# A change to a kernel

A Trainium2 kernel in raw Bass. Each change is traced through the code before it is run; then its result is given, and at the end why.

## The inputs

From the reference program:

~~~python
kernel_name = 'mk_cond_resid_d1_seqx_r2_3a38c0'
_drawn_inputs = setup_inputs
def setup_inputs(seed: int=0):
    np.random.seed(seed)
    _w = jnp.asarray
    def _rec_inputs():
        import jax
        import jax.numpy as jnp
        _rk = jax.random.key(seed)
        x = -0.0003929 + 0.9999 * jax.random.normal(jax.random.fold_in(_rk, 1), (8, 1024, 512), jnp.float32)
        _lenS = 1024 - jax.random.randint(jax.random.fold_in(_rk, 7), (8,), 0, max(1, 1024 // 4) + 1, jnp.int32)
        _lenS2 = 1024 - jax.random.randint(jax.random.fold_in(_rk, 8), (8,), 0, max(1, 1024 // 4) + 1, jnp.int32)
        itok_BxS_2_50255 = jax.random.randint(jax.random.fold_in(_rk, 11), (8, 1024), 2, 25128, jnp.int32)
        cond_1024 = -0.00920427 + 1.00102 * jax.random.normal(jax.random.fold_in(_rk, 12), (8, 512), jnp.float32)
        return (x, itok_BxS_2_50255, cond_1024)
    x, itok_BxS_2_50255, cond_1024 = _rec_inputs()
    def _L0_cond_setup():
        import jax, jax.numpy as jnp
        import numpy as np
        HASH_PRIME = 5099
        MIN_CAPACITY = 4
        key = jax.random.key(seed)
        ks = jax.random.split(key, 8)
        B, T, D, F, E = (8, 1024, 512, 1024, 16)
        return {'x': jax.random.normal(ks[0], (B, T, D), dtype=jnp.float32), 'token_ids': jax.random.randint(ks[1], (B, T), 0, 50257, dtype=jnp.int32), 'shift_state': jax.random.normal(ks[2], (B, D), dtype=jnp.float32), 'time_maa_k': jax.random.uniform(ks[3], (D,), dtype=jnp.float32), 'time_maa_r': jax.random.uniform(ks[4], (D,), dtype=jnp.float32), 'w_recept': jax.random.normal(ks[5], (D, D), dtype=jnp.float32) * 0.02, 'w_key': jax.random.normal(ks[6], (E, D, F), dtype=jnp.float32) * 0.02, 'w_value': jax.random.normal(ks[7], (E, F, D), dtype=jnp.float32) * 0.02}
    _L0_cond_all = _L0_cond_setup()
    _L0_cond_in = {k: v for k, v in _L0_cond_all.items() if k in ('time_maa_k', 'time_maa_r', 'w_recept', 'w_key', 'w_value')}
    del _L0_cond_all
    return {'x': x, 'itok_BxS_2_50255': itok_BxS_2_50255, 'cond_1024': cond_1024, 'L0_cond_time_maa_k': _L0_cond_in['time_maa_k'], 'L0_cond_time_maa_r': _L0_cond_in['time_maa_r'], 'L0_cond_w_recept': _L0_cond_in['w_recept'], 'L0_cond_w_key': _L0_cond_in['w_key'], 'L0_cond_w_value': _L0_cond_in['w_value']}
def setup_inputs(seed=0):
    import zlib
    import numpy as np
    out = dict(_drawn_inputs(seed))
    spreads = {}
    factors = {'cond_1024': 8.0, 'L0_cond_time_maa_r': 8.0, 'L0_cond_w_recept': 6.101}
    for name, (base, spread) in spreads.items():
        noise = np.random.default_rng([zlib.crc32(name.encode()), seed]).standard_normal(out[name].shape)
        drawn = base * np.exp(spread * noise) if base else spread * noise
        out[name] = jnp.asarray(drawn.astype(out[name].dtype))
    for name, factor in factors.items():
        out[name] = (out[name] * factor).astype(out[name].dtype)
    return out
~~~

## The kernel

This version passes the check below. Parts that the changes do not touch are left out, as marked.

~~~python
from contextlib import ExitStack
import concourse.bass as bass
from concourse import mybir
F32 = mybir.dt.float32
F32R = mybir.dt.float32r
BF16 = mybir.dt.bfloat16
I32 = mybir.dt.int32
ALU = mybir.AluOpType
ACT = mybir.ActivationFunctionType
AX_X = mybir.AxisListType.X
HASH_PRIME = 5099
P = 128
RAW_SLOTS = 3
H_SLOTS = 3
MIX_SLOTS = 3
def moe_token_shift(nc, xs, ids, maa_k, maa_r, w_recept, w_key, w_value, out):
    B, T = ids.shape
    E, D, F = w_key.shape
    N = B * T
    C = N // E
    J = N // P
    ST = C // P
# ... lines 23 to 32 stand in the diff
        def psum(name):
# ... lines 34 to 40 stand in the diff
        row_cur = sb("row_cur", [P, A], I32)
        row_prev = sb("row_prev", [P, A], I32)
        row_out = sb("row_out", [P, A], I32)
# ... lines 44 to 53 stand in the diff
        mix = sb("mix", [P, MIX_SLOTS, C], F32)
        xk_hi = sb("xk_hi", [P, KD, C], F32R)
        xk_lo = sb("xk_lo", [P, KD, C], F32R)
        xr_hi = sb("xr_hi", [P, KD, C], F32R)
        xr_lo = sb("xr_lo", [P, KD, C], F32R)
        hid = sb("hid", [P, H_SLOTS, C], F32)
# ... lines 60 to 127 stand in the diff
        s_raw = [sem(f"s_raw{i}") for i in range(RAW_SLOTS)]
        s_cur = [[sem(f"s_cur{b}{t}") for t in range(ST)] for b in range(2)]
# ... lines 130 to 141 stand in the diff
        s_whi = sem("s_whi")
        s_wlo = sem("s_wlo")
        s_dx = sem("s_dx")
        s_T = sem("s_T")
        s_xT = sem("s_xT")
        s_mix = sem("s_mix")
        s_xhi = sem("s_xhi")
        s_xlo = sem("s_xlo")
        s_R = sem("s_R")
        s_gate = sem("s_gate")
        s_U = sem("s_U")
        s_relu = sem("s_relu")
        s_sq = sem("s_sq")
        s_hhi = sem("s_hhi")
        s_hlo = sem("s_hlo")
        s_D = sem("s_D")
        s_y = sem("s_y")
        s_res = sem("s_res")
        wr_raw = raw[:, 0:2, :].rearrange("p s (h d) -> p (s h) d", d=D)
        block = ctx.enter_context(nc.Block())
        @block.sync
        def _(sp):
            sp.dma_start(id_i, ids.rearrange("b (q j) -> (b q) j", j=J)).then_inc(s_ids, 16)
# ... lines 165 to 170 left out
            value = w_value.rearrange("e (c i p) d -> e c p i d", p=P, i=FPC)
            for n in range(E * NCH):
                e, c = divmod(n, NCH)
                if n < 2:
                    sp.wait_ge(s_wrT, KD)
                if n >= RAW_SLOTS:
                    sp.wait_ge(s_wlo, n - RAW_SLOTS + 1)
                slot = raw[:, n % RAW_SLOTS, :]
                if c < KD:
                    sp.dma_start(slot, key[e, c]).then_inc(s_raw[n % RAW_SLOTS], 16)
                else:
                    sp.dma_start(slot.rearrange("p (i d) -> p i d", i=FPC),
# ... lines 183 to 242 stand in the diff
        def weight_dst(n, key, value):
            c = n % NCH
            return key[:, c, :] if c < KD else value[:, (c - KD) * FPC:(c - KD + 1) * FPC, :].rearrange(
                "p i d -> p (i d)")
        @block.scalar
        def _(act):
# ... lines 249 to 259 stand in the diff
                act.copy(xT[:, n % 2, :], tx[n % 2][:, :]).then_inc(s_xT, 1)
            def split_mix(e, k):
                for i, hi in enumerate((xr_hi, xk_hi)):
                    v = (e * KD + k) * 2 + i
                    act.wait_ge(s_mix, v + 1)
                    act.copy(hi[:, k, :], mix[:, v % MIX_SLOTS, :]).then_inc(s_xhi, 1)
            def relu(n):
                act.wait_ge(s_U, n + 1)
                if n >= H_SLOTS:
                    act.wait_ge(s_hlo, n - H_SLOTS + 1)
                act.activation(hid[:, n % H_SLOTS, :], acc[n % 4][:, :], ACT.Relu).then_inc(s_relu, 1)
            def split_hidden(n):
                act.wait_ge(s_sq, n + 1)
                act.copy(h_hi[:, n % KF, :], hid[:, n % H_SLOTS, :]).then_inc(s_hhi, 1)
            def sigmoid(e, t):
                act.wait_ge(s_R, e * ST + t + 1)
# ... lines 276 to 301 stand in the diff
                    relu(n)
                    if m > 0:
                        split_hidden(n - 1)
                    if m < NCH - KD:
# ... lines 306 to 382 stand in the diff
                                  wr_hi[:, k, :].bitcast(F32), ALU.subtract).then_inc(s_wrlo, 1)
            def split_weight(n):
# ... lines 385 to 390 stand in the diff
                dve.tensor_tensor(dxrow[:, t, :], dxrow[:, t, :], xrow[:, e % 2, t, :],
                                  ALU.subtract).then_inc(s_dx, 1)
            def mix_sum(e, k, i):
                n = e * KD + k
                v = 2 * n + i
                if i == 0:
                    dve.wait_ge(s_xT, n + 1)
                if v >= MIX_SLOTS:
                    dve.wait_ge(s_xlo, v - MIX_SLOTS + 1)
                dve.scalar_tensor_tensor(mix[:, v % MIX_SLOTS, :], td[n % 2][:, :],
                                         (maar, maak)[i][:, k:k + 1], xT[:, n % 2, :],
                                         ALU.mult, ALU.add).then_inc(s_mix, 1)
            def split_mix(e, k, i):
                v = (e * KD + k) * 2 + i
                dve.wait_ge(s_xhi, v + 1)
                dve.tensor_tensor((xr_lo, xk_lo)[i][:, k, :], mix[:, v % MIX_SLOTS, :],
                                  (xr_hi, xk_hi)[i][:, k, :].bitcast(F32), ALU.subtract).then_inc(s_xlo, 1)
            def square(n):
                dve.wait_ge(s_relu, n + 1)
                h = hid[:, n % H_SLOTS, :]
                dve.tensor_tensor(h, h, h, ALU.mult).then_inc(s_sq, 1)
            def split_hidden(n):
                dve.wait_ge(s_hhi, n + 1)
                dve.tensor_tensor(h_lo[:, n % KF, :], hid[:, n % H_SLOTS, :],
                                  h_hi[:, n % KF, :].bitcast(F32), ALU.subtract).then_inc(s_hlo, 1)
            def result(e, t):
                n = e * ST + t
                dve.wait_ge(s_D, n + 1)
                dve.scalar_tensor_tensor(gate[:, t, :], acc[t][:, :], mask[:, n:n + 1], gate[:, t, :],
                                         ALU.mult, ALU.mult).then_inc(s_y, 1)
# ... lines 421 to 448 stand in the diff
                    square(n)
                    if m > 0:
# ... lines 451 to 476 stand in the diff
                for k in range(KD):
                    bank = (tx[0], td[0], tx[1], td[1])[k]
                    for r in range(KD):
# ... lines 480 to 498 stand in the diff
                pe.matmul(bank[:, :], hi, m_lo, start=False, stop=False)
                return pe.matmul(bank[:, :], lo, m_hi, start=False, stop=last)
            def receptance(e, t):
                if e > 0:
                    pe.wait_ge(s_y, (e - 1) * ST + t + 1)
                for k in range(KD):
                    if t == 0:
                        pe.wait_ge(s_xlo, (e * KD + k) * 2 + 1)
                    rows = slice(t * P, (t + 1) * P)
                    mm = triple(acc[t], xr_hi[:, k, rows], xr_lo[:, k, rows], wr_hi[:, k, :], wr_lo[:, k, :],
                                k == 0, k == KD - 1)
                mm.then_inc(s_R, 1)
            def up(e, m):
                n = e * KF + m
                if m < ST:
                    pe.wait_ge(s_gate, e * ST + m + 1)
                else:
                    pe.wait_ge(s_relu, n - 3)
                cols = slice(m * P, (m + 1) * P)
                for k in range(KD):
                    if m == 0:
                        pe.wait_ge(s_wlo, e * NCH + k + 1)
                        pe.wait_ge(s_xlo, (e * KD + k) * 2 + 2)
# ... lines 522 to 528 stand in the diff
                    if t == 0:
                        if k % FPC == 0:
                            pe.wait_ge(s_wlo, e * NCH + KD + k // FPC + 1)
# ... lines 532 to 550 stand in the diff
            for t in range(ST):
                receptance(0, t)
# ... lines 553 to 569 stand in the diff
    from concourse import mybir as _mybir
    from concourse.bass_utils import run_bass_kernel_spmd as _run
    x = _np.asarray(inputs["x"])
    cond = _np.asarray(inputs["cond_1024"])
    B, T, D = x.shape
    arrays = {
        "xs": _np.concatenate([cond[:, None, :], x], axis=1).reshape(B * (T + 1), D),
        "token_ids": _np.ascontiguousarray(inputs["itok_BxS_2_50255"]),
        "time_maa_k": _np.ascontiguousarray(inputs["L0_cond_time_maa_k"]),
        "time_maa_r": _np.ascontiguousarray(inputs["L0_cond_time_maa_r"]),
        "w_recept": _np.ascontiguousarray(inputs["L0_cond_w_recept"]),
        "w_key": _np.ascontiguousarray(inputs["L0_cond_w_key"]),
# ... lines 582 to 584 left out
    args = [nc.dram_tensor(name, a.shape, _mybir.dt.from_np(a.dtype), kind="ExternalInput").ap()
            for name, a in arrays.items()]
    out = nc.dram_tensor("out", (B * T, D), _mybir.dt.float32, kind="ExternalOutput").ap()
    moe_token_shift(nc, *args, out)
    r = _run(nc, [arrays], core_ids=[0])
    return r.results[0]["out"].reshape(B, T, D)
~~~

## The check

Each version is built for the chip and then run in the instruction-level simulator with its race detector on. The run must end, and the outputs must be finite and agree with the reference within bounds. A version can fail by a data race, a semaphore race, a deadlock, NaN or inf, wrong values, a read of memory that it has not written, or a refusal by the build. The simulator fills memory that was never written with NaN and refuses most reads of bytes that still belong to an earlier tile. The race detector takes semaphore waits and drains, with what follows from them, as order. Queue order serves between TensorE's matmuls and transposes, except in the row-tile case below; on another engine it does not order a compute instruction's write after an earlier compute instruction's read, whatever the distance. It also counts as data races, when nothing orders them, two engines on one PSUM bank and 32-partition quadrant, reads included; two matmuls from different row tiles of one tiling mode into one bank and quadrant; and two Pool instructions in which different Q7 cores both read or both write the same 16 partitions, the cores being counted from each operand's start partition. A wait on an engine's compute instruction covers its earlier compute instructions. Most reads of SBUF or PSUM bytes last written under another tensor's name are refused, padding included.

## Change 1, to the kernel above

~~~diff
--- before.py
+++ after.py
@@ -23,10 +23,13 @@
     A = N // P
     KD, KF = D // P, F // P
     assert E & (E - 1) == 0 and E * C == N and T & (T - 1) == 0 and T % J == 0
-    assert D == 512 and F % P == 0 and ST == KD == 4 and KF == 8
+    assert D == 512 and F == 2 * D and ST == KD == 4 and KF == 8
+    unhash = pow(HASH_PRIME, -1, E)
     CHUNK = F
     FPC = CHUNK // D
     NCH = KD + KF // FPC
+    N_CONST = 7
+    ROUTE_TOTALS, ROUTE_DROPS = 7, 22
     with ExitStack() as ctx:
         def sb(name, shape, dt):
             return ctx.enter_context(nc.sbuf_tensor(name, shape, dt))
@@ -34,7 +37,7 @@
             return ctx.enter_context(nc.psum_tensor(name, [P, 512], F32))
         def sem(name):
             return ctx.enter_context(nc.semaphore(name))
-        ident = sb("ident", [P, P], F32)
+        ident = sb("ident", [P, P], F32R)
         maak = sb("maak", [P, KD], F32)
         maar = sb("maar", [P, KD], F32)
         mask = sb("mask", [P, A], F32)
@@ -44,10 +47,52 @@
         wr_hi = sb("wr_hi", [P, KD, D], F32R)
         wr_lo = sb("wr_lo", [P, KD, D], F32R)
         raw = sb("raw", [P, RAW_SLOTS, CHUNK], F32)
+        with ExitStack() as routing:
+            def rt(name, shape, dt=F32):
+                return routing.enter_context(nc.sbuf_tensor(name, shape, dt))
+            identf = rt("identf", [P, P])
+            residue = rt("residue", [P, E, J], I32)
+            residue_b = rt("residue_b", [P, E, J], BF16)
+            segment = rt("segment", [P, E, J], BF16)
+            onehot = rt("onehot", [P, E, J], BF16)
+            cum = rt("cum", [P, E, J])
+            prod = rt("prod", [P, E, J])
+            tri = rt("tri", [P, P], BF16)
+            ones = rt("ones", [P, P], BF16)
+            totals = rt("totals", [P, E], BF16)
+            drop_total = rt("drop_total", [P, 1], BF16)
+            index_b = rt("index_b", [P, P, J], BF16)
+            index_j = rt("index_j", [P, J], BF16)
+            oh_b = rt("oh_b", [P, P, J], BF16)
+            oh_a = rt("oh_a", [P, A, J], BF16)
+            oh_aw = rt("oh_aw", [P, 2, A, J], BF16)
+            b_b = rt("b_b", [P, J], BF16)
+            a_b = rt("a_b", [P, J], BF16)
+            wide = {name: rt(name, [P, J], dt) for name, dt in (
+                ("id_i", I32), ("id_low", I32), ("id_low_b", BF16), ("e_i", I32), ("e_f", F32),
+                ("slot_keep", F32), ("within", F32), ("keep", F32), ("drop", F32), ("drop_cum", F32),
+                ("drop_rank", F32), ("slot_drop", F32), ("slot_diff", F32), ("slot_i", I32),
+                ("b_i", I32), ("a_i", I32), ("ones_j", F32))}
+            slot_base = rt("slot_base", [P, E])
+            off = rt("off", [P, E])
+            filled = rt("filled", [P, E])
+            empty = rt("empty", [P, E])
+            empty_incl = rt("empty_incl", [P, E])
+            empty_excl = rt("empty_excl", [P, E])
+            lane = rt("lane", [P, 1])
+            slot_pos = rt("slot_pos", [P, ST])
+            tok_j = rt("tok_j", [P, A])
+            tok_f = rt("tok_f", [P, A])
+            tok_i = rt("tok_i", [P, A], I32)
+            batch_i = rt("batch_i", [P, A], I32)
+            batch_f = rt("batch_f", [P, A])
+        id_i = wide["id_i"][:, :]
         wk_hi = sb("wk_hi", [P, KD, F], F32R)
         wk_lo = sb("wk_lo", [P, KD, F], F32R)
         wv_hi = sb("wv_hi", [P, KF, D], F32R)
         wv_lo = sb("wv_lo", [P, KF, D], F32R)
+        rows_hi = wk_hi[:, :, :].rearrange("p t (i d) -> p t i d", i=2)
+        rows_lo = wk_lo[:, :, :].rearrange("p t (i d) -> p t i d", i=2)
         xrow = sb("xrow", [P, 2, ST, D], F32)
         dxrow = sb("dxrow", [P, ST, D], F32)
         xT = sb("xT", [P, 2, C], F32)
@@ -60,68 +105,12 @@
         h_hi = sb("h_hi", [P, KF, C], F32R)
         h_lo = sb("h_lo", [P, KF, C], F32R)
         gate = sb("gate", [P, ST, D], F32)
-        xflat = xrow[:, :, :, :].rearrange("p a t d -> p (a t d)")
-        onehot = xflat[:, 0:E * J].rearrange("p (e j) -> p e j", e=E)
-        cum = xflat[:, E * J:2 * E * J].rearrange("p (e j) -> p e j", e=E)
-        prod = xflat[:, 2 * E * J:3 * E * J].rearrange("p (e j) -> p e j", e=E)
-        keepmask = xflat[:, 3 * E * J:4 * E * J].rearrange("p (e j) -> p e j", e=E)
-        small = gate[:, :, :].rearrange("p t d -> p (t d)")
-        cursor = [0]
-        def scratch(n, dt=F32):
-            at = cursor[0]
-            cursor[0] += n
-            v = small[:, at:at + n]
-            return v if dt == F32 else v.bitcast(dt)
-        id_i = scratch(J, I32)
-        e_i = scratch(J, I32)
-        e_f = scratch(J)
-        slot_keep = scratch(J)
-        within = scratch(J)
-        keep = scratch(J)
-        drop = scratch(J)
-        drop_cum = scratch(J)
-        drop_rank = scratch(J)
-        slot_drop = scratch(J)
-        slot_diff = scratch(J)
-        slot_f = scratch(J)
-        slot_i = scratch(J, I32)
-        b_i = scratch(J, I32)
-        a_i = scratch(J, I32)
-        b_f = scratch(J)
-        a_f = scratch(J)
-        iota_e = scratch(E)
-        slot_base = scratch(E)
-        off = scratch(E)
-        filled = scratch(E)
-        empty = scratch(E)
-        empty_incl = scratch(E)
-        empty_excl = scratch(E)
-        ones_j = scratch(J)
-        lane = scratch(1)
-        slot_pos = scratch(ST)
-        tok_j = scratch(A)
-        tok_f = scratch(A)
-        tok_i = scratch(A, I32)
-        batch_i = scratch(A, I32)
-        batch_f = scratch(A)
-        assert cursor[0] <= ST * D
-        bfs = dxrow[:, :, :].rearrange("p t d -> p (t d)").bitcast(BF16)
-        tri = bfs[:, 512:512 + P]
-        ones = bfs[:, 640:640 + P]
-        totals = bfs[:, 768:768 + E]
-        drop_total = bfs[:, 784:786]
-        iota_row = bfs[:, 800:800 + P]
-        OHS = 8
-        oh_b = mix[:, :, :].rearrange("p s c -> p (s c)").bitcast(BF16)[:, 0:OHS * P].rearrange(
-            "p (s b) -> p s b", s=OHS)
-        oh_a = hid[:, :, :].rearrange("p s c -> p (s c)").bitcast(BF16)[:, 0:OHS * 2 * A].rearrange(
-            "p (s h a) -> p s h a", s=OHS, h=2)
         acc = [psum(f"acc{i}") for i in range(4)]
         tx = [psum(f"tx{i}") for i in range(2)]
         td = [psum(f"td{i}") for i in range(2)]
         count_ps = acc[0]
         drop_ps = acc[1]
-        inv_ps = acc[2]
+        inv_ps = (acc[2], acc[3])
         s_ids = sem("s_ids")
         s_maa = sem("s_maa")
         s_wrec = [sem(f"s_wrec{k}") for k in range(KD)]
@@ -130,12 +119,17 @@
         s_prev = [sem(f"s_prev{t}") for t in range(ST)]
         s_scat = [[sem(f"s_scat{b}{t}") for t in range(ST)] for b in range(2)]
         s_zero = sem("s_zero")
+        s_table = sem("s_table")
         s_const = sem("s_const")
+        s_index = sem("s_index")
         s_route = sem("s_route")
         s_count = sem("s_count")
         s_oh = sem("s_oh")
         s_inv = sem("s_inv")
         s_rows = sem("s_rows")
+        s_ident = sem("s_ident")
+        s_rhi = sem("s_rhi")
+        s_rlo = sem("s_rlo")
         s_wrT = sem("s_wrT")
         s_wrhi = sem("s_wrhi")
         s_wrlo = sem("s_wrlo")
@@ -183,60 +177,70 @@
                                  value[e, c - KD]).then_inc(s_raw[n % RAW_SLOTS], 16)
         @block.gpsimd
         def _(pool):
-            pool.memset(ident[:, :], 0.0).then_inc(s_zero, 1)
-            pool.memset(tri, 1.0).then_inc(s_zero, 1)
-            pool.memset(ones, 1.0).then_inc(s_const, 1)
-            pool.memset(ones_j, 1.0).then_inc(s_const, 1)
-            pool.memset(keepmask, 1.0).then_inc(s_zero, 1)
-            pool.iota(iota_e, [[1, E]], base=0, channel_multiplier=0,
-                      allow_small_or_imprecise_dtypes=True).then_inc(s_const, 1)
-            pool.iota(slot_base, [[C, E]], base=-1, channel_multiplier=0,
-                      allow_small_or_imprecise_dtypes=True).then_inc(s_const, 1)
-            pool.iota(iota_row, [[1, P]], base=0, channel_multiplier=0,
-                      allow_small_or_imprecise_dtypes=True).then_inc(s_const, 1)
-            pool.iota(lane, [[0, 1]], base=0, channel_multiplier=1,
-                      allow_small_or_imprecise_dtypes=True).then_inc(s_const, 1)
-            pool.iota(slot_pos, [[P, ST]], base=0, channel_multiplier=1,
-                      allow_small_or_imprecise_dtypes=True).then_inc(s_const, 1)
+            small_ints = {"allow_small_or_imprecise_dtypes": True}
+            pool.iota(residue[:, :, :], [[unhash, E], [0, J]], base=0,
+                      channel_multiplier=0).then_inc(s_table, 1)
+            pool.memset(segment[:, :, :], 1.0).then_inc(s_zero, 1)
+            pool.wait_ge(s_zero, 1)
+            pool.memset(segment[:, :, 0:1], 0.0).then_inc(s_table, 1)
+            pool.memset(tri[:, :], 1.0).then_inc(s_zero, 1)
+            pool.memset(ones[:, :], 1.0).then_inc(s_const, 1)
+            pool.memset(identf[:, :], 0.0).then_inc(s_zero, 1)
+            pool.wait_ge(s_zero, 2)
+            pool.affine_select(out=tri[:, :], in_=tri[:, :], compare_op=ALU.is_gt, fill=0.0,
+                               base=0, pattern=[[1, P]], channel_multiplier=-1).then_inc(s_const, 1)
+            pool.iota(slot_base[:, :], [[C, E]], base=-1, channel_multiplier=0,
+                      **small_ints).then_inc(s_const, 1)
+            pool.memset(wide["ones_j"][:, :], 1.0).then_inc(s_const, 1)
+            pool.iota(lane[:, :], [[0, 1]], base=0, channel_multiplier=1,
+                      **small_ints).then_inc(s_const, 1)
+            pool.iota(slot_pos[:, :], [[P, ST]], base=0, channel_multiplier=1,
+                      **small_ints).then_inc(s_const, 1)
             pool.wait_ge(s_zero, 3)
-            pool.affine_select(out=ident[:, :], in_=ident[:, :], compare_op=ALU.not_equal, fill=1.0,
+            pool.affine_select(out=identf[:, :], in_=identf[:, :], compare_op=ALU.not_equal, fill=1.0,
                                base=0, pattern=[[-1, P]], channel_multiplier=1).then_inc(s_const, 1)
-            pool.affine_select(out=tri, in_=tri, compare_op=ALU.is_gt, fill=0.0,
-                               base=0, pattern=[[1, P]], channel_multiplier=-1).then_inc(s_const, 1)
-            pool.memset(keepmask[:, :, 0:1], 0.0).then_inc(s_const, 1)
+            pool.iota(index_j[:, :], [[1, J]], base=0, channel_multiplier=0,
+                      **small_ints).then_inc(s_index, 1)
+            pool.iota(index_b[:, :, :], [[1, P], [0, J]], base=0, channel_multiplier=0,
+                      **small_ints).then_inc(s_index, 1)
             def gather(e, t, rows, dst, s):
                 a = e * ST + t
                 pool.indirect_dma_start(dst, None, xs,
                                         bass.IndirectOffsetOnAxis(rows[:, a:a + 1], 0)).then_inc(s, 16)
-            def gather_prev(e):
+            def gather_prev(e, t):
                 if e > 0:
-                    pool.wait_ge(s_T, KD * e)
-                for t in range(ST):
-                    gather(e, t, row_prev, dxrow[:, t, :], s_prev[t])
-            def gather_cur(e):
-                for t in range(ST):
-                    if e >= 2:
-                        pool.wait_ge(s_scat[e % 2][t], 16 * (e // 2))
-                    gather(e, t, row_cur, xrow[:, e % 2, t, :], s_cur[e % 2][t])
+                    pool.wait_ge(s_rlo, 2 * (ST * (e - 1) + t + 1))
+                gather(e, t, row_prev, dxrow[:, t, :], s_prev[t])
+            def gather_cur(e, t):
+                if e >= 2:
+                    pool.wait_ge(s_scat[e % 2][t], 16 * (e // 2))
+                gather(e, t, row_cur, xrow[:, e % 2, t, :], s_cur[e % 2][t])
             def scatter(e, t):
                 a = e * ST + t
                 pool.wait_ge(s_res, e * ST + t + 1)
                 pool.indirect_dma_start(out, bass.IndirectOffsetOnAxis(row_out[:, a:a + 1], 0),
                                         xrow[:, e % 2, t, :], None).then_inc(s_scat[e % 2][t], 16)
             pool.wait_ge(s_rows, 1)
-            gather_prev(0)
-            gather_cur(0)
-            gather_cur(1)
-            gather_prev(1)
+            for t in range(ST):
+                gather_cur(0, t)
+                gather_prev(0, t)
+            pool.wait_ge(s_rows, 2)
+            for t in range(ST):
+                gather_cur(1, t)
+            for t in range(ST):
+                gather_prev(1, t)
             for e in range(E):
+                more = e + 2 < E
                 scatter(e, 0)
                 scatter(e, 1)
-                if e + 2 < E:
-                    gather_prev(e + 2)
                 scatter(e, 2)
+                if more:
+                    for t in range(ST):
+                        gather_prev(e + 2, t)
                 scatter(e, 3)
-                if e + 2 < E:
-                    gather_cur(e + 2)
+                if more:
+                    for t in range(ST):
+                        gather_cur(e + 2, t)
             for b in range(2):
                 for t in range(ST):
                     pool.wait_ge(s_scat[b][t], 16 * (E // 2))
@@ -249,11 +253,18 @@
             def split_weight(n):
                 e, c = divmod(n, NCH)
                 act.wait_ge(s_raw[n % RAW_SLOTS], 16 * (n // RAW_SLOTS + 1))
-                if e > 0 and c == 0:
-                    act.wait_ge(s_U, KF * e)
+                if c == 0:
+                    act.wait_ge(s_T, KD * (e + 1))
                 if e > 0 and c == KD:
                     act.wait_ge(s_D, ST * e)
                 act.copy(weight_dst(n, wk_hi, wv_hi), raw[:, n % RAW_SLOTS, :]).then_inc(s_whi, 1)
+            def split_rows(e):
+                if e > 0:
+                    act.wait_ge(s_U, KF * e)
+                for t in range(ST):
+                    act.wait_ge(s_dx, e * ST + t + 1)
+                    act.copy(rows_hi[:, t, 0, :], xrow[:, e % 2, t, :]).then_inc(s_rhi, 1)
+                    act.copy(rows_hi[:, t, 1, :], dxrow[:, t, :]).then_inc(s_rhi, 1)
             def copy_xT(e, k):
                 n = e * KD + k
                 act.wait_ge(s_T, n + 1)
@@ -276,26 +287,21 @@
                 if e > 0:
                     act.wait_ge(s_res, (e - 1) * ST + t + 1)
                 act.activation(gate[:, t, :], acc[t][:, :], ACT.Sigmoid).then_inc(s_gate, 1)
+            act.wait_ge(s_const, N_CONST)
+            act.copy(ident[:, :], identf[:, :]).then_inc(s_ident, 1)
             for k in range(KD):
                 act.wait_ge(s_wrT, k + 1)
                 act.copy(wr_hi[:, k, :], (tx[0], td[0], tx[1], td[1])[k][:, :]).then_inc(s_wrhi, 1)
-            for c in range(RAW_SLOTS):
-                split_weight(c)
-            def mixes(e, weights):
-                copy_xT(e, 0)
-                copy_xT(e, 1)
-                split_mix(e, 0)
-                split_mix(e, 1)
-                for k in (2, 3):
-                    if weights:
-                        split_weight(weights.pop(0))
+            def mixes(e):
+                split_rows(e)
+                for k in range(KD):
                     copy_xT(e, k)
                     split_mix(e, k)
-                for n in weights:
-                    split_weight(n)
+                for c in range(KD):
+                    split_weight(e * NCH + c)
                 for t in range(ST):
                     sigmoid(e, t)
-            mixes(0, [RAW_SLOTS])
+            mixes(0)
             for e in range(E):
                 for m in range(KF):
                     n = e * KF + m
@@ -306,77 +312,104 @@
                         split_weight(e * NCH + KD + m)
                 split_hidden(n)
                 if e + 1 < E:
-                    mixes(e + 1, [(e + 1) * NCH + c for c in range(KD)])
+                    mixes(e + 1)
         @block.vector
         def _(dve):
             steps = [0]
-            def step(ins):
+            v = {name: t[:, :] for name, t in wide.items()}
+            def step(ins, read_next=True):
                 steps[0] += 1
                 ins.then_inc(s_route, 1)
-                dve.wait_ge(s_route, steps[0])
-            def over_j(v):
-                return v.unsqueeze(2).to_broadcast([P, E, J])
-            def over_e(v):
-                return v.unsqueeze(1).to_broadcast([P, E, J])
+                if read_next:
+                    dve.wait_ge(s_route, steps[0])
+            def over_j(w):
+                return w[:, :].unsqueeze(2).to_broadcast([P, w.shape[1], J])
+            def over(w, n):
+                return w.unsqueeze(1).to_broadcast([P, n, J])
+            dve.wait_ge(s_table, 2)
+            step(dve.tensor_scalar(residue[:, :, :], residue[:, :, :], E - 1, None, ALU.bitwise_and))
+            step(dve.tensor_copy(residue_b[:, :, :], residue[:, :, :]), False)
             dve.wait_ge(s_ids, 16)
-            step(dve.tensor_scalar(e_i, id_i, E - 1, None, ALU.bitwise_and))
-            step(dve.tensor_scalar(e_i, e_i, HASH_PRIME % E, None, ALU.mult))
-            step(dve.tensor_scalar(e_i, e_i, E - 1, None, ALU.bitwise_and))
-            step(dve.tensor_copy(e_f, e_i))
-            dve.wait_ge(s_const, 10)
-            step(dve.tensor_tensor(onehot, over_e(e_f), over_j(iota_e), ALU.is_equal))
-            step(dve.tensor_tensor_scan(cum.rearrange("p e j -> p (e j)"),
-                                        keepmask.rearrange("p e j -> p (e j)"),
-                                        onehot.rearrange("p e j -> p (e j)"), 0.0, ALU.mult, ALU.add))
-            step(dve.tensor_copy(totals, cum[:, :, J - 1]))
+            step(dve.tensor_scalar(v["id_low"], v["id_i"], E - 1, None, ALU.bitwise_and))
+            step(dve.tensor_copy(v["id_low_b"], v["id_low"]))
+            step(dve.tensor_tensor(onehot[:, :, :], over(v["id_low_b"], E), residue_b[:, :, :],
+                                   ALU.is_equal))
+            step(dve.tensor_tensor_scan(cum[:, :, :].rearrange("p e j -> p (e j)"),
+                                        segment[:, :, :].rearrange("p e j -> p (e j)"),
+                                        onehot[:, :, :].rearrange("p e j -> p (e j)"), 0.0,
+                                        ALU.mult, ALU.add))
+            step(dve.tensor_copy(totals[:, :], cum[:, :, J - 1]), False)
+            assert steps[0] == ROUTE_TOTALS
+            step(dve.tensor_scalar(v["e_i"], v["id_low"], HASH_PRIME % E, None, ALU.mult))
+            step(dve.tensor_scalar(v["e_i"], v["e_i"], E - 1, None, ALU.bitwise_and))
+            step(dve.tensor_copy(v["e_f"], v["e_i"]), False)
+            dve.wait_ge(s_const, N_CONST)
             dve.wait_ge(s_count, 1)
-            step(dve.tensor_tensor(off, count_ps[:, 0:E], slot_base, ALU.add))
-            step(dve.tensor_tensor(cum, cum, over_j(off), ALU.add))
-            step(dve.tensor_tensor(prod, cum, onehot, ALU.mult))
-            step(dve.tensor_reduce(slot_keep, prod.rearrange("p e j -> p j e"), AX_X, ALU.add))
-            step(dve.scalar_tensor_tensor(within, e_f, -float(C), slot_keep, ALU.mult, ALU.add))
-            step(dve.tensor_scalar(keep, within, float(C), None, ALU.is_lt))
-            step(dve.tensor_scalar(drop, within, float(C), None, ALU.is_ge))
-            step(dve.tensor_tensor_scan(drop_cum, ones_j, drop, 0.0, ALU.mult, ALU.add))
-            step(dve.tensor_copy(drop_total[:, 0:1], drop_cum[:, J - 1:J]))
-            step(dve.tensor_scalar(filled, count_ps[:, E:2 * E], float(C), None, ALU.min))
-            step(dve.tensor_scalar(empty, filled, -1.0, float(C), ALU.mult, ALU.add))
-            step(dve.tensor_tensor_scan(empty_incl, ones_j[:, 0:E], empty, 0.0, ALU.mult, ALU.add))
-            step(dve.tensor_tensor(empty_excl, empty_incl, empty, ALU.subtract))
+            step(dve.tensor_tensor(off[:, :], count_ps[:, 0:E], slot_base[:, :], ALU.add), False)
+            step(dve.tensor_scalar(filled[:, :], count_ps[:, E:2 * E], float(C), None, ALU.min))
+            step(dve.tensor_tensor(cum[:, :, :], cum[:, :, :], over_j(off), ALU.add), False)
+            step(dve.tensor_scalar(empty[:, :], filled[:, :], -1.0, float(C), ALU.mult, ALU.add))
+            step(dve.tensor_tensor(prod[:, :, :], cum[:, :, :], onehot[:, :, :], ALU.mult), False)
+            step(dve.tensor_tensor_scan(empty_incl[:, :], v["ones_j"][:, 0:E], empty[:, :], 0.0,
+                                        ALU.mult, ALU.add))
+            step(dve.tensor_reduce(v["slot_keep"], prod[:, :, :].rearrange("p e j -> p j e"), AX_X,
+                                   ALU.add), False)
+            step(dve.tensor_tensor(empty_excl[:, :], empty_incl[:, :], empty[:, :], ALU.subtract))
+            step(dve.scalar_tensor_tensor(v["within"], v["e_f"], -float(C), v["slot_keep"],
+                                          ALU.mult, ALU.add))
+            step(dve.tensor_scalar(v["drop"], v["within"], float(C), None, ALU.is_ge))
+            step(dve.tensor_tensor_scan(v["drop_cum"], v["ones_j"], v["drop"], 0.0, ALU.mult, ALU.add))
+            step(dve.tensor_copy(drop_total[:, :], v["drop_cum"][:, J - 1:J]), False)
+            assert steps[0] == ROUTE_DROPS
+            step(dve.tensor_scalar(v["keep"], v["within"], float(C), None, ALU.is_lt), False)
             dve.wait_ge(s_count, 2)
-            step(dve.tensor_scalar(drop_rank, drop_cum, drop_ps[:, 0:1], -1.0, ALU.add, ALU.add))
-            step(dve.tensor_tensor(prod, over_e(drop_rank), over_j(empty_excl), ALU.is_ge))
-            step(dve.tensor_tensor(prod, prod, over_j(filled), ALU.mult))
-            step(dve.tensor_reduce(slot_drop, prod.rearrange("p e j -> p j e"), AX_X, ALU.add))
-            step(dve.tensor_tensor(slot_drop, slot_drop, drop_rank, ALU.add))
-            step(dve.tensor_tensor(slot_diff, slot_keep, slot_drop, ALU.subtract))
-            step(dve.tensor_tensor(slot_diff, slot_diff, keep, ALU.mult))
-            step(dve.tensor_tensor(slot_f, slot_diff, slot_drop, ALU.add))
-            step(dve.tensor_copy(slot_i, slot_f))
-            step(dve.tensor_scalar(b_i, slot_i, P - 1, None, ALU.bitwise_and))
-            step(dve.tensor_scalar(a_i, slot_i, P.bit_length() - 1, None, ALU.logical_shift_right))
-            step(dve.tensor_copy(b_f, b_i))
-            step(dve.tensor_copy(a_f, a_i))
-            for j in range(J):
-                if j >= OHS:
-                    dve.wait_ge(s_inv, j - OHS + 1)
-                dve.tensor_scalar(oh_b[:, j % OHS, :], iota_row, b_f[:, j:j + 1], None, ALU.is_equal)
-                dve.tensor_scalar(oh_a[:, j % OHS, 0, :], iota_row[:, 0:A], a_f[:, j:j + 1], lane,
-                                  ALU.is_equal, ALU.mult)
-                dve.tensor_scalar(oh_a[:, j % OHS, 1, :], iota_row[:, 0:A], a_f[:, j:j + 1], float(j),
-                                  ALU.is_equal, ALU.mult).then_inc(s_oh, 1)
-            dve.wait_ge(s_inv, J)
-            step(dve.tensor_copy(tok_j, inv_ps[:, A:2 * A]))
-            step(dve.scalar_tensor_tensor(tok_f, inv_ps[:, 0:A], float(J), tok_j, ALU.mult, ALU.add))
-            step(dve.tensor_copy(tok_i, tok_f))
-            step(dve.tensor_scalar(batch_i, tok_i, T.bit_length() - 1, None, ALU.logical_shift_right))
-            step(dve.tensor_copy(batch_f, batch_i))
-            step(dve.tensor_copy(row_out[:, :], tok_i))
-            step(dve.tensor_tensor(row_prev[:, :], tok_f, batch_f, ALU.add))
-            step(dve.scalar_tensor_tensor(row_cur[:, :], tok_f, 1.0, batch_f, ALU.add, ALU.add))
-            dve.tensor_tensor(mask[:, :].rearrange("p (e t) -> p e t", t=ST),
-                              slot_pos.unsqueeze(1).to_broadcast([P, E, ST]),
-                              filled.unsqueeze(2).to_broadcast([P, E, ST]), ALU.is_lt).then_inc(s_rows, 1)
+            step(dve.tensor_scalar(v["drop_rank"], v["drop_cum"], drop_ps[:, 0:1], -1.0,
+                                   ALU.add, ALU.add))
+            step(dve.tensor_tensor(prod[:, :, :], over(v["drop_rank"], E), over_j(empty_excl),
+                                   ALU.is_ge))
+            step(dve.tensor_tensor(prod[:, :, :], prod[:, :, :], over_j(filled), ALU.mult))
+            step(dve.tensor_reduce(v["slot_drop"], prod[:, :, :].rearrange("p e j -> p j e"), AX_X,
+                                   ALU.add))
+            step(dve.tensor_tensor(v["slot_drop"], v["slot_drop"], v["drop_rank"], ALU.add))
+            step(dve.tensor_tensor(v["slot_diff"], v["slot_keep"], v["slot_drop"], ALU.subtract))
+            step(dve.tensor_tensor(v["slot_diff"], v["slot_diff"], v["keep"], ALU.mult))
+            step(dve.tensor_tensor(v["slot_i"], v["slot_diff"], v["slot_drop"], ALU.add))
+            step(dve.tensor_scalar(v["a_i"], v["slot_i"], P.bit_length() - 1, None,
+                                   ALU.logical_shift_right), False)
+            step(dve.tensor_scalar(v["b_i"], v["slot_i"], P - 1, None, ALU.bitwise_and))
+            step(dve.tensor_copy(a_b[:, :], v["a_i"]), False)
+            step(dve.tensor_copy(b_b[:, :], v["b_i"]))
+            dve.wait_ge(s_index, 2)
+            def weigh_a(a0, a1):
+                step(dve.tensor_tensor(oh_a[:, a0:a1, :], over(a_b[:, :], a1 - a0), index_b[:, a0:a1, :],
+                                       ALU.is_equal))
+                step(dve.tensor_scalar(oh_aw[:, 0, a0:a1, :], oh_a[:, a0:a1, :], lane[:, 0:1], None,
+                                       ALU.mult), False)
+                dve.tensor_tensor(oh_aw[:, 1, a0:a1, :], oh_a[:, a0:a1, :],
+                                  over(index_j[:, :], a1 - a0), ALU.mult).then_inc(s_oh, 1)
+            def row_numbers(a0, a1, inv):
+                n = a1 - a0
+                f, i, bi, bf = (w[:, a0:a1] for w in (tok_f, tok_i, batch_i, batch_f))
+                step(dve.tensor_copy(tok_j[:, a0:a1], inv[:, n:2 * n]))
+                step(dve.scalar_tensor_tensor(f, inv[:, 0:n], float(J), tok_j[:, a0:a1],
+                                              ALU.mult, ALU.add))
+                step(dve.tensor_copy(i, f))
+                step(dve.tensor_scalar(bi, i, T.bit_length() - 1, None, ALU.logical_shift_right))
+                step(dve.tensor_copy(bf, bi))
+                step(dve.scalar_tensor_tensor(row_cur[:, a0:a1], f, 1.0, bf, ALU.add, ALU.add), False)
+                step(dve.tensor_tensor(row_prev[:, a0:a1], f, bf, ALU.add), False)
+                dve.tensor_copy(row_out[:, a0:a1], i).then_inc(s_rows, 1)
+            step(dve.tensor_tensor(oh_b[:, :, :], over(b_b[:, :], P), index_b[:, :, :], ALU.is_equal),
+                 False)
+            weigh_a(0, ST)
+            step(dve.tensor_tensor(mask[:, :].rearrange("p (e t) -> p e t", t=ST),
+                                   slot_pos[:, :].unsqueeze(1).to_broadcast([P, E, ST]),
+                                   filled[:, :].unsqueeze(2).to_broadcast([P, E, ST]), ALU.is_lt), False)
+            dve.wait_ge(s_inv, 1)
+            row_numbers(0, ST, inv_ps[0])
+            weigh_a(ST, A)
+            dve.wait_ge(s_inv, 2)
+            row_numbers(ST, A, inv_ps[1])
             for k in range(KD):
                 dve.wait_ge(s_wrhi, k + 1)
                 dve.tensor_tensor(wr_lo[:, k, :], (tx[0], td[0], tx[1], td[1])[k][:, :],
@@ -385,6 +418,12 @@
                 dve.wait_ge(s_whi, n + 1)
                 dve.tensor_tensor(weight_dst(n, wk_lo, wv_lo), raw[:, n % RAW_SLOTS, :],
                                   weight_dst(n, wk_hi, wv_hi).bitcast(F32), ALU.subtract).then_inc(s_wlo, 1)
+            def split_rows(e):
+                for t in range(ST):
+                    for i, row in enumerate((xrow[:, e % 2, t, :], dxrow[:, t, :])):
+                        dve.wait_ge(s_rhi, 2 * (e * ST + t) + i + 1)
+                        dve.tensor_tensor(rows_lo[:, t, i, :], row, rows_hi[:, t, i, :].bitcast(F32),
+                                          ALU.subtract).then_inc(s_rlo, 1)
             def diff(e, t):
                 dve.wait_ge(s_prev[t], 16 * (e + 1))
                 dve.wait_ge(s_cur[e % 2][t], 16 * (e // 2 + 1))
@@ -421,28 +460,20 @@
                 dve.wait_ge(s_y, n + 1)
                 dve.tensor_tensor(xrow[:, e % 2, t, :], gate[:, t, :], xrow[:, e % 2, t, :],
                                   ALU.add).then_inc(s_res, 1)
-            def mixes(e, between):
-                mix_sum(e, 0, 0)
-                mix_sum(e, 0, 1)
-                mix_sum(e, 1, 0)
-                split_mix(e, 0, 0)
-                mix_sum(e, 1, 1)
-                split_mix(e, 0, 1)
-                split_mix(e, 1, 0)
-                split_mix(e, 1, 1)
-                between[0]()
-                for k in (2, 3):
-                    mix_sum(e, k, 0)
-                    mix_sum(e, k, 1)
-                    split_mix(e, k, 0)
-                    split_mix(e, k, 1)
-                    between[k - 1]()
-            for c in range(RAW_SLOTS):
-                split_weight(c)
+            def mixes(e, after):
+                split_rows(e)
+                for k in range(KD):
+                    for i in range(2):
+                        mix_sum(e, k, i)
+                    for i in range(2):
+                        split_mix(e, k, i)
+                    after[k]()
+                for c in range(KD):
+                    split_weight(e * NCH + c)
             for t in range(ST):
                 diff(0, t)
             dve.wait_ge(s_maa, 32)
-            mixes(0, [lambda: split_weight(RAW_SLOTS), lambda: None, lambda: None])
+            mixes(0, [lambda: None] * KD)
             for e in range(E):
                 for m in range(KF):
                     n = e * KF + m
@@ -451,26 +482,17 @@
                         split_hidden(n - 1)
                     if m < NCH - KD:
                         split_weight(e * NCH + KD + m)
-                    elif e + 1 < E:
-                        diff(e + 1, m - (NCH - KD))
+                    elif e + 1 < E and m < NCH - KD + 2:
+                        for t in (0, 1):
+                            diff(e + 1, 2 * (m - (NCH - KD)) + t)
                 split_hidden(n)
-                if e + 1 == E:
+                if e + 1 < E:
+                    mixes(e + 1, [lambda: result(e, 0), lambda: result(e, 1), lambda: result(e, 2),
+                                  lambda: None])
+                    result(e, 3)
+                else:
                     for t in range(ST):
                         result(e, t)
-                    continue
-                w = (e + 1) * NCH
-                def after_pair():
-                    split_weight(w)
-                    result(e, 0)
-                def after_2():
-                    split_weight(w + 1)
-                    result(e, 1)
-                def after_3():
-                    split_weight(w + 2)
-                    result(e, 2)
-                    split_weight(w + 3)
-                    result(e, 3)
-                mixes(e + 1, [after_pair, after_2, after_3])
         @block.tensor
         def _(pe):
             def transpose_w_recept():
@@ -480,19 +502,20 @@
                         if k == 0:
                             pe.wait_ge(s_wrec[r], 16)
                         last = pe.transpose(bank[:, r * P:(r + 1) * P], wr_raw[:, r, k * P:(k + 1) * P],
-                                            ident[:, :])
+                                            identf[:, :])
                     last.then_inc(s_wrT, 1)
             def transposes(e, k):
                 n = e * KD + k
                 if n >= 2:
                     pe.wait_ge(s_mix, 2 * (n - 1))
                 for t in range(ST):
-                    if k == 0:
-                        pe.wait_ge(s_dx, e * ST + t + 1)
-                    pe.transpose(tx[n % 2][:, t * P:(t + 1) * P], xrow[:, e % 2, t, k * P:(k + 1) * P],
-                                 ident[:, :])
-                    last = pe.transpose(td[n % 2][:, t * P:(t + 1) * P], dxrow[:, t, k * P:(k + 1) * P],
-                                        ident[:, :])
+                    cols = slice(k * P, (k + 1) * P)
+                    for i, bank in enumerate((tx[n % 2], td[n % 2])):
+                        if k == 0:
+                            pe.wait_ge(s_rlo, 2 * (e * ST + t) + i + 1)
+                        into = bank[:, t * P:(t + 1) * P]
+                        pe.matmul(into, rows_hi[:, t, i, cols], ident[:, :], start=True, stop=False)
+                        last = pe.matmul(into, rows_lo[:, t, i, cols], ident[:, :], start=False, stop=True)
                 last.then_inc(s_T, 1)
             def triple(bank, hi, lo, m_hi, m_lo, first, last):
                 pe.matmul(bank[:, :], hi, m_hi, start=first, stop=False)
@@ -522,7 +545,7 @@
                     mm = triple(acc[m % 4], wk_hi[:, k, cols], wk_lo[:, k, cols], xk_hi[:, k, :],
                                 xk_lo[:, k, :], k == 0, k == KD - 1)
                 mm.then_inc(s_U, 1)
-            def down(e, t):
+            def down(e, t, half_way=None):
                 pe.wait_ge(s_relu, e * KF + 5 + t)
                 rows = slice(t * P, (t + 1) * P)
                 for k in range(KF):
@@ -532,19 +555,24 @@
                         pe.wait_ge(s_hlo, e * KF + k + 1)
                     mm = triple(acc[t], h_hi[:, k, rows], h_lo[:, k, rows], wv_hi[:, k, :], wv_lo[:, k, :],
                                 k == 0, k == KF - 1)
+                    if k == KF // 2 - 1 and half_way:
+                        half_way()
                 mm.then_inc(s_D, 1)
-            pe.wait_ge(s_const, 10)
+            pe.wait_ge(s_const, N_CONST)
+            pe.wait_ge(s_route, ROUTE_TOTALS)
+            pe.matmul(count_ps[:, 0:E], tri[:, :], totals[:, :], start=True, stop=True)
+            pe.matmul(count_ps[:, E:2 * E], ones[:, :], totals[:, :], start=True,
+                      stop=True).then_inc(s_count, 1)
             transpose_w_recept()
-            pe.wait_ge(s_route, 7)
-            pe.matmul(count_ps[:, 0:E], tri, totals, start=True, stop=True)
-            pe.matmul(count_ps[:, E:2 * E], ones, totals, start=True, stop=True).then_inc(s_count, 1)
-            pe.wait_ge(s_route, 16)
-            pe.matmul(drop_ps[:, 0:1], tri, drop_total[:, 0:1], start=True, stop=True).then_inc(s_count, 1)
-            for j in range(J):
-                pe.wait_ge(s_oh, j + 1)
-                pe.matmul(inv_ps[:, 0:2 * A], oh_b[:, j % OHS, :],
-                          oh_a[:, j % OHS, :, :].rearrange("p h a -> p (h a)"),
-                          start=(j == 0), stop=(j == J - 1)).then_inc(s_inv, 1)
+            pe.wait_ge(s_route, ROUTE_DROPS)
+            pe.matmul(drop_ps[:, 0:1], tri[:, :], drop_total[:, :], start=True, stop=True).then_inc(s_count, 1)
+            for n, (a0, a1) in enumerate(((0, ST), (ST, A))):
+                pe.wait_ge(s_oh, n + 1)
+                for j in range(J):
+                    mm = pe.matmul(inv_ps[n][:, 0:2 * (a1 - a0)], oh_b[:, :, j], oh_aw[:, :, a0:a1, j],
+                                   start=(j == 0), stop=(j == J - 1))
+                mm.then_inc(s_inv, 1)
+            pe.wait_ge(s_ident, 1)
             pe.wait_ge(s_wrlo, KD)
             for k in range(KD):
                 transposes(0, k)
@@ -553,17 +581,18 @@
             for e in range(E):
                 for m in range(KF):
                     up(e, m)
-                more = e + 1 < E
-                if more:
-                    transposes(e + 1, 0)
-                    transposes(e + 1, 1)
+                if e + 1 == E:
+                    for t in range(ST):
+                        down(e, t)
+                    continue
+                down(e, 0)
+                down(e, 1, lambda: transposes(e + 1, 0))
+                transposes(e + 1, 1)
+                down(e, 2, lambda: transposes(e + 1, 2))
+                transposes(e + 1, 3)
+                down(e, 3)
                 for t in range(ST):
-                    down(e, t)
-                    if more and t < 2:
-                        transposes(e + 1, 2 + t)
-                if more:
-                    for t in range(ST):
-                        receptance(e + 1, t)
+                    receptance(e + 1, t)
 def kernel(**inputs):
     import numpy as _np
     import concourse.bacc as _bacc
~~~

### Trace

1. The hunks in order.
 - Constants: `N_CONST = 7`, `ROUTE_TOTALS, ROUTE_DROPS = 7, 22`.
 - `ident` becomes F32R. A scoped stack `routing` holds about 50 SBUF tensors and closes before `wk_hi` is allocated. `rows_hi` and `rows_lo` are views of `wk_hi` and `wk_lo`.
 - The old overlays in `xrow`, `gate`, `dxrow`, `mix` and `hid` go. `inv_ps` becomes `acc[2]` and `acc[3]`.
 - New semaphores are `s_table`, `s_index`, `s_ident`, `s_rhi` and `s_rlo`.
 - Pool: constants are rebuilt, and gathers start in two batches at `s_rows` 1 and 2.
 - ScalarE: `ident` copy, `split_rows`, and weight splits moved after `s_T`.
 - VectorE: routing rewritten, the inverse table built in two parts, `split_rows` added, order of `mixes` changed.
 - TensorE: transposes become pairs of matmuls, the inverse is computed in two groups, and `down` is interleaved with transposes.

2. Shapes. `ids` is 8 x 1024, so N = 8192, E = 16, C = 512, J = 64, A = 64, ST = 4, D = 512, F = 1024. A permanent sum shows whether the overlay is needed. `ident` to `row_out` take 1568 bytes, `wr_*` 16384, `raw` 12288, `wk_*` and `wv_*` 65536, `xrow` 16384, `dxrow` 8192, `xT` 4096, `mix` 6144, `xk_*` and `xr_*` 32768, `hid` 6144, `h_*` 32768, `gate` 8192. The total is 210464 bytes. The Trainium skill's SBUF page gives about 208 KiB usable, or 212992 bytes. That fits with about 2.5 KB left, so the closed `routing` tensors must share bytes with the later ones.

3. Which later tensors do they share with? Routing offsets from the common base, small tensors padded to 32 bytes:
 - `identf` 0–512, `residue` to 4608, `residue_b`, `segment`, `onehot` to 10752, `cum` to 14848, `prod` to 18944, `tri`, `ones`, `totals`, `drop_total` to 19520.
 - `index_b` (128 x 64 x 2 = 16384) to 35904, `index_j` to 36032, `oh_b` to 52416, `oh_a` to 60608, `oh_aw` (2 x 64 x 64 x 2 = 16384) to 76992.
 - `b_b`, `a_b` to 77248, `wide` (16 x 256 + 128) to 81472, six `[P, E]` tensors to 81856, `lane`, `slot_pos` to 81920, then `tok_j`, `tok_f`, `tok_i`, `batch_i`, `batch_f` to 83200.

 The later tensors start at that base: `wk_*` and `wv_*` cover 0–65536, `xrow` 65536–81920, `dxrow` 81920–90112. Slot 0 of `xrow` is 65536–73728, inside `oh_aw`. `dxrow[:, 0, :]` is 81920–83968, over the five token tensors. A different small padding shifts this by some tens of bytes and does not remove a 16 KiB overlap.

4. Are the `wk` overlays ordered? The first writes are ScalarE's `act.copy(rows_hi[:, t, 0, :], ...)` after `act.wait_ge(s_dx, ...)`. VectorE issues `diff(0, t)` after `dve.wait_ge(s_inv, 2)`, so TensorE's reads of `oh_b` are covered. ScalarE's own read of `identf` needs more than queue order. The later `s_wrhi` increment covers it, VectorE waits for `s_wrhi` before `diff`, and ScalarE then waits for `s_dx`. Closed by `dve.wait_ge(s_wrhi, k + 1)`.

5. Are the `xrow` and `dxrow` overlays ordered? VectorE runs `weigh_a(0, ST)`, the mask, `dve.wait_ge(s_inv, 1)`, `row_numbers(0, ST, inv_ps[0])`. The last line of that helper increments `s_rows` to 1. VectorE then goes straight to `weigh_a(ST, A)` and later `row_numbers(ST, A, inv_ps[1])`.
 Pool does `pool.wait_ge(s_rows, 1)`, then for t = 0..3 `gather_cur(0, t)` and `gather_prev(0, t)`. For e = 0 neither has a further wait. So the DMA writes bytes 65536–73728 and 81920–90112 once `s_rows` is 1.

6. What does VectorE touch meanwhile? `weigh_a(4, 64)` writes `oh_aw[:, 0, 4:64, :]`, bytes 60608 + 512 to 68800, and `oh_aw[:, 1, 4:64, :]`, bytes 69312 to 76992. With 128 bytes per a, `xrow[:, 0, 0, :]` (65536–67584) covers a from 38 to 54 of half 0. The other three gathers run over the rest of half 0 and over half 1 to a = 38. No wait puts those DMA writes after the VectorE writes or before them. The next Pool wait is `s_rows` 2, after the gathers are issued.
 TensorE then reads `oh_aw[:, :, a0:a1, j]` for all 64 j after `s_oh` 2, also unordered with the gathers. `row_numbers(4, 64)` writes `tok_j[:, 4:64]` and the others inside `dxrow[:, 0, :]`, which `gather_prev(0, 0)` is writing. This is a write against a write by different agents, with no order on any schedule.

7. Could the first batch be safe because its data is finished? Only the a < 4 part is finished, through `s_inv` 1. The bytes of a = 38..63 are written later. `gather_cur(1, t)` fills 73728–81920 after `s_rows` 2, when all routing reads of those bytes are past; that batch closes.

8. Route counts. Before totals: two `residue` steps, two `id_low` steps, `onehot`, `cum`, `totals` = 7. Then three `e_*` steps (10), `off`, `filled`, `cum`, `empty`, `prod`, `empty_incl`, `slot_keep`, `empty_excl` (18), `within`, `drop`, `drop_cum`, `drop_total` = 22. Both match. `s_const` gets `ones`, `tri`, `slot_base`, `ones_j`, `lane`, `slot_pos`, `identf` = 7, which matches.

9. Transposes: each slice has a `start=True` and a `start=False` matmul back to back, so clearing the bank's bits cuts into no open group, and finished slices keep their data. In the main loop, `transposes(e + 1, 3)` waits for the k = 1 mix. VectorE reaches that after `result(e, 0)`, which needs only `down(e, 0)`, already issued. No cycle. `gather_prev(e + 2, t)` waits for `s_rlo` of expert e + 1, after the last readers of `dxrow`.

10. Weighing. Steps 5 and 6 give an unordered write pair on `oh_aw`/`xrow` and another on the token tensors/`dxrow`, met before any output exists. A refused read under another tensor's name (TensorE on `oh_aw`, or VectorE on `xrow`) could follow, but only after the conflicting writes. The forecast is a data race between the first gathers and the second half of the inverse table.

Verdict before the run: it fails with a data race (chance of passing: 6 in 100).

### Result

The version read memory that it had not written, or went out of bounds.

~~~text
RuntimeError: Attempt to read data for sbuf tensor oh_aw (id: 31) accessed memory that's potentially conflicting with
  - xrow (line 35, 
~~~

## Trying a fix

Step 6 found it: the refused read of `oh_aw` is of bytes that the first gathers wrote under `xrow`; the printed message is cut at `line 35`. A repair must keep both gather targets off live routing bytes; moving `xrow` and `dxrow` behind `gate` preserves the early batch.

~~~diff
--- before.py
+++ after.py
@@ -94,6 +94,4 @@
         rows_hi = wk_hi[:, :, :].rearrange("p t (i d) -> p t i d", i=2)
         rows_lo = wk_lo[:, :, :].rearrange("p t (i d) -> p t i d", i=2)
-        xrow = sb("xrow", [P, 2, ST, D], F32)
-        dxrow = sb("dxrow", [P, ST, D], F32)
         xT = sb("xT", [P, 2, C], F32)
         mix = sb("mix", [P, MIX_SLOTS, C], F32)
@@ -106,4 +104,6 @@
         h_lo = sb("h_lo", [P, KF, C], F32R)
         gate = sb("gate", [P, ST, D], F32)
+        xrow = sb("xrow", [P, 2, ST, D], F32)
+        dxrow = sb("dxrow", [P, ST, D], F32)
         acc = [psum(f"acc{i}") for i in range(4)]
         tx = [psum(f"tx{i}") for i in range(2)]
~~~

By step 3's offsets, `xrow` now starts at 155648 and `dxrow` ends at 180224, past the routing end at 83200; the total stays 210464 bytes. `xT`, `mix` and the start of `xk_hi` take the shared bytes, but their first writes follow `s_T`, hence `s_rlo` and all routing reads. The remaining risk is a second fault in the rewritten routing or transpose order, which the early stop may have hidden. Chance of passing: 87 in 100.

The patched version passed the check.

The pass confirms that moving both gather targets ends the refusal, with the early first batch kept; the patched version was not run on a chip. It cures the fault: no wait was added, and the early gathers now write bytes that no routing tensor uses. It gives up no part of the change. Moving `dxrow` was not tested apart from moving `xrow`.

## Why change 1 failed

The rule is in the check's text: most reads of SBUF or PSUM bytes last written under another tensor's name are refused. Only matmuls read `oh_aw`, and the first group finished before `s_rows` 1, so the refused read is in the second group. Which gather wrote the bytes is not named.

A chip would be harmed too (not run): gathered rows can replace one-hot weights and give wrong row numbers.

The older kernel overlaid `xrow` as well, but raised `s_rows` once, after all routing, and used views of the same tensor.

The trace in hindsight. Steps 2, 3, 5 and 6 reached the cause, and their byte counts hold on a recount. Step 10 chose the wrong symptom: "A refused read under another tensor's name ... could follow, but only after the conflicting writes". It assumed that unordered writes are reported before a later refused read. The check's text states both rules and no precedence. TensorE reads `oh_aw` after `s_oh` 2, with the first gathers released at `s_rows` 1, before the second `weigh_a`, so a refused read deserved at least equal rank.

Step 7 is too narrow. It lists "a = 38..63" as the bytes written later, but slot 0 also covers half 1, where a = 4 to 38 is still to be written.

The second pair named in step 6, the token tensors under `dxrow[:, 0, :]`, is the same allocation fault. The patched version does not have it: `dxrow` is moved too, and the token tensors now lie under `xk_hi`, first written after routing.

To carry over. When a change releases a consumer part-way through a phase whose scratch is scoped, lay out the bytes and check that what the early consumer writes does not reuse scratch still in use. If it does, expect a refused read under another name as readily as a reported race.
